# A change to a kernel

A Trainium2 kernel in raw Bass. Each change is traced through the code before it is run; then its result is given, and at the end why.

## The inputs

From the reference program:

~~~python
kernel_name = 'mk_prb_d1_jaxref_r4_9bc277'
~~~

The reference program's inputs, by name, type and shape:

~~~text
L0_attn_inputs: float32 [4, 1024, 256]
L0_attn_W_qkv: float32 [256, 768]
L0_attn_b_qkv: float32 [768]
L0_attn_W_out: float32 [256, 256]
L0_attn_b_out: float32 [256]
L0_ffn_routing_token: float32 [256]
L0_ffn_gamma_light: float32 [256]
L0_ffn_w1_light: float32 [256, 128]
L0_ffn_b1_light: float32 [128]
L0_ffn_w2_light: float32 [128, 256]
L0_ffn_b2_light: float32 [256]
L0_ffn_gamma_heavy: float32 [256]
L0_ffn_w1_heavy: float32 [256, 1024]
L0_ffn_b1_heavy: float32 [1024]
L0_ffn_w2_heavy: float32 [1024, 256]
L0_ffn_b2_heavy: float32 [256]
~~~

## The kernel

This version passes the check below. Parts that the changes do not touch are left out, as marked.

~~~python
from contextlib import ExitStack
import math
import concourse.bass as bass
from concourse import mybir
F32 = mybir.dt.float32
BF16 = mybir.dt.bfloat16
I32 = mybir.dt.int32
ALU = mybir.AluOpType
ACT = mybir.ActivationFunctionType
AX = mybir.AxisListType
P = 128
EPS_LN = 1e-5
# ... lines 13 to 20 left out
ES = 3
# ... lines 22 to 24 left out
CHUNKS = [(qb, k0, min(512, (qb + 1) * P - k0), k0 + 512 >= (qb + 1) * P)
# ... lines 26 to 33 left out
NE = len(EXPS)
EXPS_OF = [sum(1 for task in EXPS if task[0] <= k) for k in range(8)]
PVS = [(kb, h) for kb in range(8) for h in range(kb // 4, 2)]
PVS_OF = [sum(1 for kb, _ in PVS if kb <= k) for k in range(8)]
# ... lines 38 to 47 left out
TENSOR = {"T": 0.95, "MT": 0.12, "OT": 0.95, "R": 0.12, "S": 0.15, "ST": 0.25}
VECTOR = {"R1": 0.68, "MT": 0.25, "OT": 0.75, "S": 0.25, "ST": 0.2, "SMAX": 1.2}
# ... lines 50 to 55 left out
def schedule():
# ... lines 57 to 59 left out
    chains = {
# ... lines 61 to 68 left out
        ("Tensor", "ST"): [("ST",)],
# ... lines 70 to 88 left out
    for kind in ("MT", "OT", "S", "ST"):
# ... lines 90 to 108 left out
    def ready(engine, x):
        kind = x[0]
        if engine == "Tensor":
            if kind == "T":
                return latest(slot_free(), done.get(("landed", ("LQK", x[1]))))
            if kind == "C":
                return latest(slot_free(), done.get(("landed", ("LOAD", x[1], 2))))
# ... lines 116 to 118 left out
            if kind == "E":
                _, q, j = x
                n = NE * q + j - ES
                return latest(0.0 if n < 0 else after(("Scalar", ("E", n // NE, n % NE))),
                              done.get(("landed", ("LM", q, EXPS[j][1][0]))) if EXPS[j][0] == 0 else 0.0)
            if kind == "PV":
                _, q, kb, h = x
                return latest(after(("Pool", ("CAUSAL", q, kb))), done.get(("landed", ("LV", q))),
# ... lines 127 to 135 left out
        if engine == "Vector":
            if kind == "SMAX":
                return done.get(("landed", ("S_IN",)))
            if kind == "R1":
                return after(("Scalar", ("P1",) + x[1:]))
            if kind == "OT":
                return latest(after(("Tensor", x)), 0.0 if x[1] < 2 else done.get(("landed", ("SA", x[1] - 2))))
            if kind == "MT" and x[1]:
                return latest(after(("Tensor", x)), done.get(("landed", ("LM", x[1] - 1, x[2]))))
            return after(("Tensor", x))
        if engine == "Scalar":
            if kind == "P1":
                return latest(after(("Tensor", ("T",) + x[1:])), done.get(("landed", ("STORE", x[1] - 1))) if x[1] > 2 else 0.0)
            if kind == "E":
                _, q, j = x
# ... lines 151 to 181 left out
        if kind == "LOAD":
            return latest(done.get(("landed", ("STORE", x[1]))),
# ... lines 184 to 188 left out
        if kind == "S_OUT":
            return after(("Vector", ("ST",)))
        if kind == "S_IN":
            return done.get(("landed", ("S_OUT",)))
# ... lines 193 to 212 left out
    def takes(engine, x):
# ... lines 214 to 217 left out
        if kind == "C":
            _, _, n, diagonal = CHUNKS[x[3]]
# ... lines 220 to 225 left out
    def backlog(engine, x, start):
        taker = {"C": "Vector", "E": "Scalar"}.get(x[0]) if engine == "Tensor" else None
        return BEHIND * max(0.0, now[taker] - start) if taker else 0.0
    while any(chains.values()):
        best = None
        for engine in ENGINES:
            choice = []
            for (of, _), chain in chains.items():
# ... lines 234 to 243 left out
        start, engine, chain = best
        x = chain.pop(0)
# ... lines 246 to 254 left out
def layer_kernel(nc, x, W_qkv, b_qkv, W_out, b_out, rtok, g_l, w1_l, b1_l, w2_l, b2_l, g_h, w1_h, b1_h, w2_h, b2_h, out):
    B, S, E = x.shape
    T = B * S
    NT = T // P
    QKV = W_qkv.shape[1]
    HEADS = 16
    D = QKV // HEADS // 3
    SLOTS = HEADS
    NQ = T // 256
    HID_L, HID_H = w1_l.shape[1], w1_h.shape[1]
    KE = E // P
    NHC = HID_H // P
# ... lines 267 to 269 left out
    HW = QKV // 2
    W = 6 * D
    xf = x.rearrange("b s e -> (b s) e")
    of = out.rearrange("b s e -> (b s) e")
    order, slots, _ = schedule()
    place = {x: (n % FRONT_SLOTS, n // FRONT_SLOTS) for n, x in enumerate(FIRST)}
    held = [len(FIRST[s::FRONT_SLOTS]) for s in range(FRONT_SLOTS)] + [0] * (MS - FRONT_SLOTS)
    for n, x in enumerate(slots + [("OT", NQ - 1, h) for h in range(2)]):
        place[x] = n % MS, held[n % MS] + n // MS
    for f in range(NQ):
# ... lines 280 to 286 stand in the diff
    beside = FIRST[4:]
# ... lines 288 to 294 stand in the diff
            return ctx.enter_context(nc.sbuf_tensor(name, shape, dt))
        def sem(name):
            return ctx.enter_context(nc.semaphore(name))
        qkv_d = nc.dram_tensor("qkv_d", [T, QKV], F32).ap()
        sa_d = nc.dram_tensor("sa_d", [T, E], F32).ap()
        s_d = nc.dram_tensor("s_d", [T], F32).ap()
        pieces_d = nc.dram_tensor("pieces_d", [NQ, P, 3, 1024], BF16).ap()
        na_d = nc.dram_tensor("na_d", [P, 2], F32).ap()
        ps = ctx.enter_context(nc.psum_tensor("ps", [P, 8, 512], F32))
        psM = ps[:, 0:MS]
        psE = ps[:, MS:MS + ES]
        psO = ps[:, 6:8]
        psT = ps[:, 2:4]
        psA = [ps[:, 4 + 2 * u:6 + 2 * u] for u in range(2)]
# ... lines 309 to 315 left out
        earlier = sb("earlier", [P, P])
        ones = sb("ones", [P, P])
        iota256 = sb("iota256", [P, NUM_HEAVY])
        iota_i = sb("iota_i", [P, NUM_HEAVY], I32)
        tokid_i = sb("tokid_i", [P, 2, NT], I32)
        tokid = sb("tokid", [P, 2, NT], BF16)
        shared = sb("shared", [P, KE * (QKV + 1) + 3 * QKV])
        a0, a1 = KE * (QKV + 1), KE * (QKV + 1) + QKV
        w_qkv = shared[:, 0:a0].rearrange("p (k n) -> p k n", k=KE)
        bias_qkv = shared[:, a0:a1]
        qkvs = shared[:, a1:a1 + 2 * QKV].rearrange("p (b n) -> p b n", b=2)
        w2h = shared[:, 0:NHC * E].rearrange("p (c n) -> p c n", n=E)
        a2 = NHC * E
        wout = shared[:, a2:a2 + KE * E].rearrange("p (k n) -> p k n", n=E)
        w2l = shared[:, a2 + 2 * E:a2 + 3 * E]
        bias_o = shared[:, a2 + 3 * E:a2 + 5 * E].rearrange("p (k n) -> p k n", n=E)
# ... lines 332 to 338 stand in the diff
        gscore = sb("gscore", [P, NSLOT])
        skipped = sb("skipped", [24, 3])
        xr = sb("xr", [P, 2, E])
        bn6 = sb("bn6", [P, NT, 6])
        mv = sb("mv", [P, NT, 2])
        veps = sb("veps", [P, 2, NT])
        halfpow = sb("halfpow", [P, 2, NT])
        roots = sb("roots", [P, 2, NT])
        nrm = sb("nrm", [P, NT])
        rnrm = sb("rnrm", [P, NT])
# ... lines 349 to 354 left out
        QTk = sb("QTk", [P, 3, 4096], BF16)
# ... lines 356 to 380 left out
        found = sb("found", [P, 1], I32)
        candidate = sb("candidate", [P, 3], I32)
        bits = sb("bits", [P, ROUNDS, 3], I32)
        step_up = sb("step_up", [P, 3], I32)
# ... lines 385 to 389 left out
        w1l = sb("w1l", [P, KE, HID_L])
        w1h = sb("w1h", [P, KE, HID_H])
        b1l = sb("b1l", [P, 1])
        b1h = sb("b1h", [P, NHC])
        gl = sb("gl", [P, KE])
        gh = sb("gh", [P, KE])
# ... lines 396 to 403 left out
        idx = sb("idx", [P, NSLOT], I32)
# ... lines 405 to 407 left out
        for kb, region in enumerate(STRIP_AT):
# ... lines 409 to 411 left out
        k_free = QTk[:, 1:3, :].rearrange("p b w -> p (b w)").bitcast(F32)
# ... lines 413 to 417 left out
        xgT = QTk[:, 0, :].bitcast(F32).rearrange("p (k n) -> p k n", k=KE)
# ... lines 419 to 424 left out
        x_in = [sem(f"x_in{g}") for g in range(len(GROUPS))]
        wa_in = sem("wa_in")
        wc_in = sem("wc_in")
# ... lines 428 to 430 left out
        stat_done = sem("stat_done")
# ... lines 432 to 434 left out
        xT_done = sem("xT_done")
        qkv_ps = sem("qkv_ps")
# ... lines 437 to 481 left out
        g_in = [sem(f"g_in{t}") for t in range(NSLOT)]
        gx_done = sem("gx_done")
        gp_done = sem("gp_done")
        gs_done = sem("gs_done")
        gT_ps = sem("gT_ps")
        gT_done = sem("gT_done")
        hh_ps = sem("hh_ps")
        hh_done = sem("hh_done")
        ho_ps = sem("ho_ps")
        hv_half = sem("hv_half")
# ... lines 492 to 505 stand in the diff
        def _(sp):
            xt = xf.rearrange("(t p) e -> p t e", p=P)
            for g, (a, n) in enumerate(GROUPS):
                sp.dma_start(xs[:, a:a + n, :], xt[:, a:a + n, :]).then_inc(x_in[g], 16)
                if g == 0:
# ... lines 511 to 527 stand in the diff
            def load_qk(f):
                if f > 0:
                    s, at = place["T", f - 1, 1]
                    sp.wait_ge(full[s], at + 1)
                for u in range(2):
                    sp.wait_ge(qkv_st[u], 16 * (f + 1))
                for c in range(4):
                    sp.dma_start(qk[:, :, c, :], pm_rows[f:f + 1, :, 8 * c:8 * c + 8, 0:2 * D].rearrange("a p n f -> (a p) n f")
                                 ).then_inc(qk_land, 16)
            def load_v(q):
                if q < 2:
                    sp.wait_ge(dconst, N_DCONST)
                else:
                    sp.wait_ge(pv_done, NPV * (q - 1))
                for u in range(2):
                    sp.wait_ge(qkv_st[u], 16 * (q + 1))
                sp.dma_start(vext[:, q % 2, :, 0:D], pm_rows[q:q + 1, :, :, 2 * D:3 * D].rearrange("a p n f -> (a p) n f")
                             ).then_inc(v_in[q % 2], 16)
# ... lines 546 to 548 left out
            def load_pieces(f, part):
                if part == 0:
                    sp.wait_ge(pieces_st, 16 * (f + 1))
                    if f >= 3:
                        sp.wait_ge(qk_ps, NE * (f - 2))
                rows = pieces_d[f].rearrange("(c y d) k n -> y k d c n", c=4, y=2)
                for n in range(4 * part, 4 * part + 4):
                    y, i = n // len(TERMS), n % len(TERMS)
                    operand = (QTq, QTk)[y][D * i:D * (i + 1), f % 3, :].rearrange("d (c n) -> d c n", c=4)
                    sp.dma_start(operand, rows[y, TERMS[i][y]]).then_inc(qk_in[f % 3], 16)
            def load_m(f, c):
                s, at = place["MT", f, c]
                sp.wait_ge(free[s], at + 1)
                sp.dma_start(QTq[W:W + 3, f % 3, c * 1024:(c + 1) * 1024].rearrange("i (n p) -> i n p", p=P),
# ... lines 563 to 587 stand in the diff
                for h in range(2):
                    s, at = place["OT", q, h]
                    sp.wait_ge(free[s], at + 1)
                dst = sa_d.rearrange("(q n t) (j f) -> q (t j) n f", n=32, t=8, j=SLOTS)
                sp.dma_start(dst[q:q + 1].rearrange("a p n f -> (a p) n f"),
                             pmo[:, q % 2].rearrange("p c n f -> p (c n) f")).then_inc(sa_st[q % 2], 16)
            def store_s():
                s, at = place["ST",]
                sp.wait_ge(free[s], at + 1)
                sp.dma_start(s_d.rearrange("(t p) -> t p", p=P), sT[:, :]).then_inc(s_st, 16)
            def load_s():
# ... lines 599 to 603 left out
            def load_bulk():
                for u in range(2):
                    sp.wait_ge(qkv_st[u], 16 * (NT // 2))
                for dst, src in ((w2l, w2_l), (wout, W_out.rearrange("(k p) n -> p k n", p=P)),
# ... lines 608 to 610 left out
                    sp.dma_start(dst, src).then_inc(wd_in, 16)
            for u in range(2):
                sp.sem_inc(sa_st[u], 16)
            for item in order["Sync"]:
                if item[0] == "LQK":
                    load_qk(item[1])
                elif item[0] == "LV":
                    load_v(item[1])
                elif item[0] == "STORE":
                    store_pieces(item[1])
                elif item[0] == "LOAD":
                    load_pieces(item[1], item[2])
                elif item[0] == "LM":
                    load_m(item[1], item[2])
                elif item[0] == "SA":
                    store_sa(item[1])
                elif item[0] == "S_OUT":
                    store_s()
                elif item[0] == "S_IN":
                    load_s()
                elif item[0] == "BULK":
# ... lines 632 to 635 left out
            def load_c(i, u):
                sp.dma_start(sa_in[:, u], sb3[bass.ds(2 * i + u, 1)].rearrange("a p t e -> (a p) t e")).then_inc(c_in[u], 16)
                sp.dma_start(x_in2[:, u], xb3[bass.ds(2 * i + u, 1)].rearrange("a p t e -> (a p) t e")).then_inc(c_x_in[u], 16)
# ... lines 639 to 646 left out
            sp.dma_start(na_all[:, :, :], na_d.rearrange("(b g) w -> g b w", g=32)[0].partition_broadcast(P),
                         allow_slow_non_contiguous=True).then_inc(na_in, 16)
# ... lines 649 to 651 left out
            def unit(i, u, more=True):
                sp.wait_ge(ob_done, 8 * i + 4 * u + 4)
                sp.dma_start(ob3[bass.ds(2 * i + u, 1)].rearrange("a p t e -> (a p) t e"), ob[:, u]).then_inc(out_st[u], 16)
# ... lines 655 to 663 left out
            sp.wait_ge(out_st[1], 16 * B)
        @block.scalar
        def _(act):
            def normalise(t, u):
                return nc.scalar.activation(xr[:, u, :], xs[:, bass.ds(t, 1), :].rearrange("p a e -> p (a e)"),
                                            ACT.Identity, bias=xshift[:, bass.ds(t, 1)], scale=xscale[:, bass.ds(t, 1)])
            def tile_a(i, u, more=True):
                t = 2 * i + u
                if more:
                    act.wait_ge(group_of, t + 2)
                    if not (isinstance(i, int) and t == 0):
# ... lines 675 to 684 stand in the diff
                act.wait_ge(full[s], at + 1)
                if f > 0:
                    act.wait_ge(pieces_st, 16 * f)
                nc.scalar.activation(pieces[:, 0, h * 512:(h + 1) * 512], psM[:, s, :], ACT.Copy).then_inc(p1_done, 1)
            act.wait_ge(group_of, 1)
            normalise(0, 0).then_inc(xr_done, 1)
            for t in range(NT):
                tile_a(t // 2, t % 2, more=t < NT - 1)
                if t in T_AT:
                    for h in range(2):
                        first_piece(T_AT[t], h)
            def exps(q, j):
# ... lines 697 to 702 left out
                src = psE[:, (NE * q + j) % ES, 0:len(heads) * n].rearrange("p (c n) -> p c n", n=n)
                dst = strip_at[kb][:, heads[0]:heads[-1] + 1, a:a + n]
                nc.scalar.activation(dst, src, ACT.Exp, scale=SCALE).then_inc(exp_done, 1)
            def outputs(q):
# ... lines 707 to 712 left out
                nc.scalar.activation(osb[:, :], psO[:, :, :].rearrange("p h n -> p (h n)"), ACT.Copy).then_inc(osb_done, 1)
# ... lines 714 to 721 left out
            for item in order["Scalar"]:
                if item[0] == "E":
                    exps(item[1], item[2])
                elif item[0] == "P1":
                    first_piece(item[1], item[2])
                elif item[0] == "OUT":
                    outputs(item[1])
                elif item[0] == "RX":
                    route_exp(item[1])
                elif item[0] == "R":
                    route_ln(item[1])
            def hidden(i, u):
                act.wait_ge(h_ps, 2 * i + u + 1)
                if not (isinstance(i, int) and i == 0):
                    act.wait_ge(o_ps, 8 * (i - 1) + 4 * u + 4)
                nc.scalar.activation(hT[:, u, :], psO[:, u, :], ACT.Gelu, bias=b1l[:, 0:1]).then_inc(h_done, 1)
            def unit(i, u, more=True):
                for t in range(4):
                    n = 8 * i + 4 * u + t
                    act.wait_ge(saT_ps, n + 1)
                    if not (isinstance(i, int) and n < 2):
                        act.wait_ge(o_ps, n - 1)
                    nc.scalar.activation(saT[:, t % 2, :], psM[:, t % 2, 0:KE * P], ACT.Copy).then_inc(saT_done, 1)
# ... lines 745 to 754 left out
            for h in range(2):
                for t in range(4):
                    st = 4 * h + t
                    act.wait_ge(gT_ps, st + 1)
                    nc.scalar.activation(xgT[:, :, st * P:(st + 1) * P], psM[:, st % 2, 0:KE * P].rearrange(
                        "p (k n) -> p k n", k=KE), ACT.Copy).then_inc(gT_done, 1)
                for c in range(NHC):
                    m = NHC * h + c
                    act.wait_ge(hh_ps, m + 1)
                    nc.scalar.activation(hidT[:, c, h * 512:(h + 1) * 512], psO[:, m % 2, :], ACT.Gelu,
                                         bias=b1h[:, c:c + 1]).then_inc(hh_done, 1)
# ... lines 766 to 769 left out
        def _(pe):
            pe.wait_ge(consts, 2)
            def transposes_a(i, u):
                t = 2 * i + u
                pe.wait_ge(xr_done, t + 1)
                if not (isinstance(i, int) and i == 0):
                    pe.wait_ge(xT_done, t - 1)
                for k in range(KE):
                    mm = pe.transpose(psT[:, u, k * P:(k + 1) * P], xr[:, u, k * P:(k + 1) * P], ident[:, :])
                mm.then_inc(xT_ps, 1)
            def project(i, u, h):
                t = 2 * i + u
                if h == 0:
                    pe.wait_ge(xT_done, t + 1)
                    if isinstance(i, int) and t == 0:
                        pe.wait_ge(wa_in, 48)
                    if not (isinstance(i, int) and i == 0):
# ... lines 787 to 793 stand in the diff
            def tile_a(i, u):
                transposes_a(i if u == 0 else i + 1, 1 - u)
                project(i, u, 0)
                project(i, u, 1)
            transposes_a(0, 0)
            tile_a(0, 0)
            tile_a(0, 1)
            def ring_item(item):
                s, at = place[item]
                if at > 0:
                    pe.wait_ge(free[s], at)
                kind = item[0]
                if kind == "T":
                    _, f, h = item
                    pe.wait_ge(qk_land, 64 * (f + 1))
                    for b in range(4):
                        mm = pe.transpose(psM[:, s, b * P:(b + 1) * P], qk[:, 4 * h + b].rearrange("p c f -> p (c f)"), ident[:, :])
                elif kind == "C":
                    _, f, c, k = item
# ... lines 813 to 815 left out
                    mm = pe.matmul(psM[:, s, 0:n], QTq[0:W, f % 3, c * 1024 + qb * P:c * 1024 + (qb + 1) * P],
                                   QTk[0:W, f % 3, c * 1024 + k0:c * 1024 + k0 + n], start=True, stop=True)
                elif kind == "MT":
                    _, f, c = item
                    pe.wait_ge(mw_done, 4 * (4 * f + c + 1))
                    mm = pe.transpose(psM[0:24, s, 0:P // 2].bitcast(BF16), mW[:, c, :], identb[:, :])
                elif kind == "OT":
                    _, q, h = item
                    pe.wait_ge(osb_done, q + 1)
                    for b in range(4):
                        mm = pe.transpose(psM[:, s, b * P:(b + 1) * P], osb[:, (4 * h + b) * P:(4 * h + b + 1) * P], ident[:, :])
                elif kind == "R":
                    pe.wait_ge(re_done, item[1] + 1)
                    mm = pe.matmul(psM[:, s, 0:1], blockones[:, :], rsum[:, :], start=True, stop=True)
                elif kind == "S":
                    pe.wait_ge(th, search_steps(item[1]))
                    mm = pe.matmul(psM[:, s, 0:96], blockones[:, :], reach[:, :, :].rearrange("p c n -> p (c n)"),
                                   start=True, stop=True)
                else:
                    mm = pe.transpose(psM[0:NT, s, 0:P], s_tok[:, :], ident[:, :])
                mm.then_inc(full[s], 1)
            for t in range(2, FRONT_FROM):
# ... lines 838 to 841 left out
            def scores(q, j):
# ... lines 843 to 847 left out
                for k, c in enumerate(heads):
                    q0 = c * 1024 + kb * P + a
                    mm = pe.matmul(psE[:, (NE * q + j) % ES, k * n:(k + 1) * n],
                                   QTk[0:W + 3, q % 3, c * 1024 + kb * P:c * 1024 + (kb + 1) * P],
                                   QTq[0:W + 3, q % 3, q0:q0 + n], start=True, stop=True)
                mm.then_inc(qk_ps, 1)
            def product(q, kb, h):
# ... lines 855 to 857 left out
                if kb == 0 and h == 0:
                    pe.wait_ge(v_in[u], 16 * (q // 2 + 1))
                    if q > 0:
                        pe.wait_ge(osb_done, q)
                q0 = max(kb * P, 512 * h)
                n = 512 * (h + 1) - q0
                for c in range(4):
                    mm = pe.matmul(psO[32 * c:32 * c + 32, h, q0 - 512 * h:512], vext[:, u, 8 * c + kb, :],
                                   strip_at[kb][:, c, q0 - kb * P:q0 - kb * P + n],
                                   start=(kb == 0), stop=(kb == 4 * h + 3), skip_group_check=True)
# ... lines 868 to 873 stand in the diff
                items = BESIDE[t]
                for h in range(2):
                    ring_item(items[h])
                    project(t // 2, t % 2, h)
                for item in items[2:]:
                    ring_item(item)
            pe.wait_ge(qkv_done, NT)
            for item in order["Tensor"]:
                if item[0] == "E":
                    scores(item[1], item[2])
                elif item[0] == "PV":
                    product(item[1], item[2], item[3])
                else:
                    ring_item(item)
            def light_hidden(i, u):
                if isinstance(i, int) and i == 0:
# ... lines 890 to 897 stand in the diff
                    mm = pe.matmul(psO[:, u, :], w1l[:, k, :], xrT[:, k, bass.ds(1024 * i + 512 * u, 512)],
                                   start=(k == 0), stop=(k == KE - 1))
                mm.then_inc(h_ps, 1)
            light_hidden(0, 0)
            for h in range(2):
                ring_item(("OT", NQ - 1, h))
            light_hidden(0, 1)
            def transposes_c(i, u, t):
                n = 8 * i + 4 * u + t
                if t == 0:
                    pe.wait_ge(c_in[u], 16 * (i + 1))
                if not (isinstance(i, int) and n < 2):
                    pe.wait_ge(saT_done, n - 1)
                elif n == 0:
# ... lines 912 to 914 left out
                for k in range(KE):
                    mm = pe.transpose(psM[:, t % 2, k * P:(k + 1) * P], sa_in[:, u, t, k * P:(k + 1) * P], ident[:, :])
                mm.then_inc(saT_ps, 1)
            def project_c(i, u, t):
# ... lines 919 to 922 left out
                if not (isinstance(i, int) and n < 2):
# ... lines 924 to 926 left out
                for k in range(KE):
                    mm = pe.matmul(o, saT[:, t % 2, k * P:(k + 1) * P], wout[:, k, :], start=False, stop=(k == KE - 1))
                mm.then_inc(o_ps, 1)
            def unit(i, u, more=True):
                for t in range(4):
                    if t < 3:
                        transposes_c(i, u, t + 1)
                    elif more:
                        transposes_c(i if u == 0 else i + 1, 1 - u, 0)
                    project_c(i, u, t)
                    if t == 0 and more and not (isinstance(i, int) and i == 0 and u == 0):
                        light_hidden(i if u == 0 else i + 1, 1 - u)
            def prefix(out_, flags):
                pe.matmul(out_, earlier[:, :], flags, start=True, stop=False)
                o, f = (y.rearrange("p (b k) -> p b k", k=8) for y in (out_, flags))
                for d in range(1, 8):
                    mm = pe.matmul(o[:, :, d:8], ones[:, :], f[:, :, 0:8 - d], start=False, stop=(d == 7))
                return mm
            def number_slots():
                pe.wait_ge(hot_done, NT)
                for st in range(NSLOT):
                    b, hh = st // 2, st % 2
                    for k in range(8):
                        mm = pe.matmul(psS[:, 384 + 2 * st:386 + 2 * st], hotb[:, 8 * b + k, hh * P:(hh + 1) * P],
                                       tokid[:, :, 8 * b + k], start=(k == 0), stop=(k == 7))
                mm.then_inc(idx_ps, 1)
# ... lines 953 to 955 left out
            pe.wait_ge(consts, N_CONST)
# ... lines 957 to 968 left out
            for h in range(2):
                for t in range(4):
# ... lines 971 to 974 left out
                    elif st == 0:
                        pe.wait_ge(saT_done, NT)
                    for k in range(KE):
                        mm = pe.transpose(psM[:, st % 2, k * P:(k + 1) * P], xgn[:, st, k * P:(k + 1) * P], ident[:, :])
                    mm.then_inc(gT_ps, 1)
                pe.wait_ge(gT_done, 4 * h + 4)
                for c in range(NHC):
# ... lines 982 to 984 left out
                    for k in range(KE):
                        mm = pe.matmul(psO[:, m % 2, :], w1h[:, k, c * P:(c + 1) * P], xgT[:, k, h * 512:(h + 1) * 512],
                                       start=(k == 0), stop=(k == KE - 1))
                    mm.then_inc(hh_ps, 1)
                for t in range(4):
# ... lines 990 to 993 left out
                    else:
                        pe.wait_ge(ob_done, NT)
                    for c in range(NHC):
                        pe.wait_ge(hh_done, NHC * h + c + 1)
                        mm = pe.matmul(o, hidT[:, c, st * P:(st + 1) * P], w2h[:, c, :], start=(c == 0), stop=(c == NHC - 1))
                    mm.then_inc(ho_ps, 1)
        @block.vector
        def _(dve):
            def const(ins):
                ins.then_inc(dconst, 1)
# ... lines 1004 to 1010 stand in the diff
                const(dve.memset(blockones[32 * b:32 * b + 32, 32 * b:32 * b + 32], 1.0))
            def stats(g, n):
                if n == GROUPS[g][0]:
                    dve.wait_ge(x_in[g], 16)
                nc.vector.bn_stats(bn6[:, n, :], xs[:, n, :]).then_inc(bn_done, 1)
                dve.wait_ge(bn_done, 2 * n + 1)
                nc.vector.bn_aggr(mv[:, n, :], bn6[:, n, :]).then_inc(bn_done, 1)
            def invert(g):
                dve.wait_ge(stat_done, ST * g + 5)
                c = slice(GROUPS[g][0], sum(GROUPS[g]))
                nc.vector.reciprocal(rnrm[:, c], nrm[:, c]).then_inc(nrm_inv, 1)
            def evacuate(i, u):
                t = 2 * i + u
                dve.wait_ge(qkv_ps, t + 1)
                if not (isinstance(i, int) and i == 0):
                    dve.wait_ge(qkv_st[u], 16 * i)
                nc.vector.tensor_scalar(s_tok[:, bass.ds(t, 1)], psA[u][:, 1, HW:HW + 1], unscale[:, bass.ds(t, 1)], None,
                                        ALU.mult)
                nc.vector.scalar_tensor_tensor(out=qkvs[:, u, :].rearrange("p (h n) -> p h n", h=2), in0=psA[u][:, :, 0:HW],
                                               scalar=unscale[:, bass.ds(t, 1)],
                                               in1=bias_qkv.rearrange("p (h n) -> p h n", h=2),
                                               op0=ALU.mult, op1=ALU.add).then_inc(qkv_done, 1)
            for g in range(2):
                for t in range(GROUPS[g][1]):
# ... lines 1035 to 1054 stand in the diff
                if kind == "R1":
                    _, f, h = item
                    dve.wait_ge(p1_done, 2 * f + h + 1)
                    if f > 0:
                        dve.wait_ge(piece_done, 4 * (f - 1) + 2 * h + 2)
                    nc.vector.tensor_tensor(r1[:, h, :], psM[:, s, :], pieces[:, 0, h * 512:(h + 1) * 512], ALU.subtract
                                            ).then_inc(free[s], 1)
                    return
                dve.wait_ge(full[s], at + 1)
                if kind == "C":
                    _, f, c, k = item
# ... lines 1066 to 1075 left out
                        for kk in (9, 10, 11):
                            ss, aa = place["C", f, c, kk]
                            dve.wait_ge(free[ss], aa + 1)
                        nc.vector.tensor_reduce(nm[:, c, :], mx[:, c, :, :], AX.X, ALU.max, negate=True).then_inc(nm_done, 1)
                elif kind == "MT":
                    nc.vector.tensor_copy(mT[:, item[2], :], psM[0:24, s, 0:P // 2].bitcast(BF16)).then_inc(free[s], 1)
                elif kind == "S":
                    nc.vector.tensor_reduce(count[:, :], psM[:, s, 0:96].rearrange("p (c n) -> p c n", c=3), AX.X, ALU.add
                                            ).then_inc(free[s], 1)
                elif kind == "OT":
# ... lines 1086 to 1096 stand in the diff
                dve.wait_ge(rden_done, 4 * m + 2 * u + h + 1)
                if h == 0:
                    dve.wait_ge(sa_st[u], 16 * (m + 1))
                nc.vector.tensor_tensor(pmo[:, u, :, 4 * h:4 * h + 4, :].rearrange("p c n d -> p n c d"), o[:, :, :, 0:D],
                                        rden[:, h].unsqueeze(3).to_broadcast([P, 4, 4, D]), ALU.mult).then_inc(free[s], 1)
            for t in range(FRONT_FROM, NT):
                for k, item in enumerate(BESIDE[t]):
                    if k == 2:
                        evacuate((t - 1) // 2, (t - 1) % 2)
                    ring_item(item)
            evacuate(NT // 2 - 1, 1)
# ... lines 1108 to 1144 left out
            def unit(i, u, tiles=range(4)):
                for t in tiles:
                    n = 8 * i + 4 * u + t
                    if t == 0:
                        dve.wait_ge(c_x, 2 * i + u + 1)
                        if not (isinstance(i, int) and i == 0):
# ... lines 1151 to 1154 left out
            def one_hots(b):
                for k in range(8):
                    nc.vector.tensor_scalar(hotb[:, bass.ds(8 * b + k, 1), :].rearrange("p a n -> p (a n)"), iota256[:, :],
                                            slot[:, bass.ds(8 * b + k, 1)], None, ALU.is_equal).then_inc(hot_done, 1)
# ... lines 1159 to 1161 left out
            dve.wait_ge(consts, N_CONST)
# ... lines 1163 to 1180 left out
            def gathered_invert(h):
                dve.wait_ge(gp_done, ST * h + 5)
                nc.vector.reciprocal(rnrm[:, 4 * h:4 * h + 4], nrm[:, 4 * h:4 * h + 4]).then_inc(gx_done, 1)
            def gathered_normalise(h):
                dve.wait_ge(gp_done, ST * (h + 1))
# ... lines 1186 to 1219 left out
        def _(pool):
            def const(ins):
                ins.then_inc(consts, 1)
            const(pool.memset(ident[:, :], 1.0))
            pool.wait_ge(consts, 1)
            const(pool.affine_select(out=ident[:, :], in_=ident[:, :], pattern=[[-1, P]], compare_op=ALU.is_equal,
                                     fill=0.0, base=0, channel_multiplier=1))
            const(pool.memset(halfpow[:, 0, :], -0.5))
            const(pool.memset(halfpow[:, 1, :], 0.5))
            pool.wait_ge(consts, 4)
            const(pool.tensor_copy(identb[:, :], ident[:, :]))
            def factors(a, n, base, done, size):
                var, mean = mv[:, a:a + n, 1], mv[:, a:a + n, 0]
                c = slice(a, a + n)
                def then(ins, k):
                    ins.then_inc(done, 1)
                    pool.wait_ge(done, base + k)
                pool.tensor_scalar(veps[:, 0, c], var, EPS_LN, None, ALU.add).then_inc(done, 1)
                then(pool.tensor_scalar(veps[:, 1, c], var, VAR_FLOOR, None, ALU.max), 2)
                then(pool.tensor_tensor(roots[:, :, c], veps[:, :, c], halfpow[:, :, c], ALU.pow), 3)
                then(pool.tensor_tensor(nrm[:, c], roots[:, 0, c], roots[:, 1, c], ALU.mult), 4)
                then(pool.tensor_scalar(nrm[:, c], nrm[:, c], float(E) ** 0.5, 1e-12, ALU.mult, ALU.max), 5)
                pool.tensor_scalar(unscale[:, c], nrm[:, c], float(E) ** -0.5, None, ALU.mult).then_inc(done, 1)
                pool.wait_ge(*size)
                then(pool.tensor_tensor(xscale[:, c], roots[:, 0, c], rnrm[:, c], ALU.mult), 7)
# ... lines 1245 to 1254 stand in the diff
            pool.wait_ge(consts, 8)
            const(pool.affine_select(out=maskrow[:, 512 - P:512], in_=maskrow[:, 512 - P:512], pattern=[[-1, P]],
                                     compare_op=ALU.is_ge, fill=MASKED, base=0, channel_multiplier=1))
            const(pool.affine_select(out=earlier[:, :], in_=earlier[:, :], pattern=[[1, P]], compare_op=ALU.is_gt,
                                     fill=0.0, base=0, channel_multiplier=-1))
            const(pool.iota(iota_i[:, :], pattern=[[1, NUM_HEAVY]], base=0, channel_multiplier=0))
            const(pool.iota(tokid_i[:, 0, :], pattern=[[1, NT]], base=0, channel_multiplier=0))
            const(pool.iota(tokid_i[:, 1, :], pattern=[[0, NT]], base=0, channel_multiplier=1))
# ... lines 1263 to 1268 stand in the diff
                halves = slice(h * 512, (h + 1) * 512)
                pool.tensor_copy(pieces[:, 1, halves], r1[:, h, :]).then_inc(piece_done, 1)
                pool.wait_ge(piece_done, 4 * f + 2 * h + 1)
                pool.tensor_tensor(pieces[:, 2, halves], r1[:, h, :], pieces[:, 1, halves], ALU.subtract).then_inc(piece_done, 1)
            def maxima(f, c):
                pool.wait_ge(nm_done, 4 * f + c + 1)
                at = 4 * (4 * f + c)
                p = [mWb[:, c, k, :] for k in range(3)]
                pool.tensor_copy(p[0], nm[:, c, :]).then_inc(mw_done, 1)
                pool.wait_ge(mw_done, at + 1)
# ... lines 1279 to 1282 left out
            def search(r):
# ... lines 1284 to 1293 left out
                    then(pool.tensor_scalar(signed[:, :], rs[:, :], sign[:, :], None, ALU.mult), 4)
                else:
                    then(pool.tensor_scalar(step_up[:, :], count[:, :], wanted[:, :], float(1 << (32 - 2 * r)),
                                            ALU.is_ge, ALU.mult), 1)
                    for n in range(3):
                        then(pool.tensor_tensor(found[:, :], found[:, :], step_up[:, n:n + 1], ALU.add), 2 + n)
                if r < ROUNDS - 1:
                    then(pool.tensor_tensor(candidate[:, :], bits[:, r + 1, :], found[:, :].to_broadcast([P, 3]), ALU.add), 5)
                    for n in range(3):
                        pool.tensor_scalar(reach[:, n, :], signed[:, :], candidate[:, n:n + 1].bitcast(F32), None, ALU.is_ge
# ... lines 1304 to 1309 stand in the diff
                    ins = pool.memset(bits[:, n, k:k + 1], b)
            ins.then_inc(th, 1)
            pool.memset(found[:, :], 0).then_inc(th, 1)
            pool.wait_ge(wc_in, 16 * 6)
            for k in range(KE):
                pool.tensor_scalar(w1l[:, k, :], w1l[:, k, :], gl[:, k:k + 1], None, ALU.mult).then_inc(fold_done, 1)
                pool.tensor_scalar(w1h[:, k, :], w1h[:, k, :], gh[:, k:k + 1], None, ALU.mult).then_inc(fold_done, 1)
            pool.wait_ge(dconst, N_DCONST)
            for h in range(2):
                split(1, h)
# ... lines 1320 to 1344 left out
            for item in order["Pool"]:
                if item[0] == "MAX":
                    maxima(item[1], item[2])
                elif item[0] == "CAUSAL":
                    causal(item[1], item[2])
                elif item[0] == "SPLIT":
                    split(item[1], item[2])
                elif item[0] == "RA":
# ... lines 1353 to 1355 left out
                elif item[0] == "ROUTES":
                    routes()
                elif item[0] == "S":
# ... lines 1359 to 1366 left out
            pool.wait_ge(fold_done, N_FOLD)
# ... lines 1368 to 1371 left out
            def gather(h):
                for st in range(4 * h, 4 * h + 4):
                    pool.indirect_dma_start(out=xg[:, st, :], out_offset=None, in_=xf,
                                            in_offset=bass.IndirectOffsetOnAxis(ap=idx[:, st:st + 1], axis=0)).then_inc(g_in[st], 16)
            def gathered_factors(h):
                pool.wait_ge(gx_done, 9 * h + 8)
                factors(4 * h, 4, ST * h, gp_done, (gx_done, 9 * h + 9))
# ... lines 1379 to 1386 left out
            for st in range(NSLOT):
                pool.wait_ge(hv_done, st + 1)
                pool.indirect_dma_start(out=of, out_offset=bass.IndirectOffsetOnAxis(ap=idx[:, st:st + 1], axis=0),
# ... lines 1390 to 1396 left out
def kernel(**inputs):
# ... lines 1398 to 1407 left out
    for i, (shape, dtype) in enumerate(_OUTS):
# ... lines 1409 to 1413 left out
~~~

## The check

Each version is built for the chip and then run in the instruction-level simulator with its race detector on. The run must end, and the outputs must be finite and agree with the reference within bounds. A version can fail by a data race, a semaphore race, a deadlock, NaN or inf, wrong values, a read of memory that it has not written, or a refusal by the build. The simulator fills memory that was never written with NaN and refuses most reads of bytes that still belong to an earlier tile.

## Change 1, to the kernel above

~~~diff
--- before.py
+++ after.py
@@ -280,7 +280,7 @@
         for h in range(2):
             place["R1", f, h] = place["T", f, h]
     ST = 10
-    GROUPS = [(0, 2), (2, 2), (4, 10), (14, 18)]
+    GROUPS = [(0, 2), (2, 2), (4, 4), (8, 8), (16, 16)]
     def search_steps(r):
         return N_SEARCH + 8 * r
     FRONT_FROM = NT // 2
@@ -288,7 +288,7 @@
     cuts = [len(beside) * k // (NT - FRONT_FROM) for k in range(NT - FRONT_FROM + 1)]
     BESIDE = {FRONT_FROM + k: beside[cuts[k]:cuts[k + 1]] for k in range(NT - FRONT_FROM)}
     T_AT = {8: 0, 14: 1}
-    N_DCONST, N_CONST, N_FOLD = 9, 15, 5
+    N_DCONST, N_CONST, N_FOLD = 8, 15, 5
     N_SEARCH = 3
     with ExitStack() as ctx:
         def sb(name, shape, dt=F32):
@@ -332,7 +332,6 @@
         bias_h = shared[:, a2 + 5 * E:a2 + 6 * E]
         rt_row = shared[:, a2 + 6 * E:a2 + 7 * E]
         xrT = sb("xrT", [P, KE, T])
-        xT = sb("xT", [P, 2, KE, P])
         gdot = sb("gdot", [P, NSLOT])
         gu = sb("gu", [P, NSLOT])
         gw = sb("gw", [P, NSLOT])
@@ -492,14 +491,12 @@
         hv_done = sem("hv_done")
         add_st = [sem(f"add_st{t}") for t in range(NSLOT)]
         group_of = sem("group_of")
-        xc_st = [sem(f"xc_st{u}") for u in range(2)]
+        one_rows = sem("one_rows")
         c_x_in = [sem(f"c_x_in{u}") for u in range(2)]
         gn_done = sem("gn_done")
         gu_done = sem("gu_done")
-        def transposed(t, u):
-            if isinstance(t, int) and t >= FRONT_FROM:
-                return xrT[:, :, t * P:(t + 1) * P]
-            return xT[:, u]
+        def transposed(t):
+            return xrT[:, :, t * P:(t + 1) * P]
         pm_rows = qkv_d.rearrange("(q n t) (j f) -> q (t j) n f", n=32, t=8, j=SLOTS)
         block = ctx.enter_context(nc.Block())
         @block.sync
@@ -511,17 +508,15 @@
                     sp.dma_start(w_qkv[:, :, 0:QKV], W_qkv.rearrange("(k p) n -> p k n", p=P)).then_inc(wa_in, 16)
                     sp.dma_start(w_qkv[:, :, QKV:QKV + 1], rtok.rearrange("(k p o) -> p k o", p=P, o=1), allow_slow_non_contiguous=True).then_inc(wa_in, 16)
                     sp.dma_start(bias_qkv, b_qkv.partition_broadcast(P)).then_inc(wa_in, 16)
-            for dst, src in ((w1l[:, :, :], w1_l.rearrange("(k p) n -> p k n", p=P)),
-                             (w1h[:, :, :], w1_h.rearrange("(k p) n -> p k n", p=P)),
-                             (b1l[:, :], b1_l.rearrange("(p o) -> p o", o=1)),
-                             (b1h[:, :], b1_h.rearrange("(k p) -> p k", p=P)),
-                             (gl[:, :], g_l.rearrange("(k p) -> p k", p=P)),
-                             (gh[:, :], g_h.rearrange("(k p) -> p k", p=P))):
-                sp.dma_start(dst, src, allow_slow_non_contiguous=True).then_inc(wc_in, 16)
+            def load_light():
+                for dst, src in ((w1l[:, :, :], w1_l.rearrange("(k p) n -> p k n", p=P)),
+                                 (w1h[:, :, :], w1_h.rearrange("(k p) n -> p k n", p=P)),
+                                 (b1l[:, :], b1_l.rearrange("(p o) -> p o", o=1)),
+                                 (b1h[:, :], b1_h.rearrange("(k p) -> p k", p=P)),
+                                 (gl[:, :], g_l.rearrange("(k p) -> p k", p=P)),
+                                 (gh[:, :], g_h.rearrange("(k p) -> p k", p=P))):
+                    sp.dma_start(dst, src, allow_slow_non_contiguous=True).then_inc(wc_in, 16)
             def store_qkv(i, u):
-                if not (isinstance(i, int) and 2 * i + u >= FRONT_FROM):
-                    sp.wait_ge(xT_done, 2 * i + u + 1)
-                    sp.dma_start(xrT[:, :, bass.ds((2 * i + u) * P, P)], xT[:, u]).then_inc(xc_st[u], 16)
                 sp.wait_ge(qkv_done, 2 * i + u + 1)
                 sp.dma_start(qkv_d.rearrange("(t p) n -> p t n", p=P)[:, bass.ds(2 * i + u, 1), :],
                              qkvs[:, u:u + 1, :]).then_inc(qkv_st[u], 16)
@@ -563,25 +558,26 @@
                              mT[:, c, :]).then_inc(m_in[c], 16)
             for t in range(NT):
                 store_qkv(t // 2, t % 2)
-                if t == 4:
+                if t == 3:
                     load_qk(0)
+                elif t == 5:
+                    load_v(0)
                 elif t == 6:
-                    load_v(0)
+                    load_light()
                 elif t == 9:
                     load_qk(1)
-                elif t == 11:
+                elif t == 10:
                     store_pieces(0)
-                elif t == 12:
-                    for part in range(3):
-                        load_pieces(0, part)
+                elif t in (11, 12, 13):
+                    load_pieces(0, t - 11)
                 elif t == 15:
                     load_v(1)
-                elif t == 17:
+                elif t == 16:
                     store_pieces(1)
+                elif t == 18:
                     load_qk(2)
-                elif t == 19:
-                    for part in range(3):
-                        load_pieces(1, part)
+                elif t in (20, 21, 22):
+                    load_pieces(1, t - 20)
                 elif t in (NT - 6, NT - 4, NT - 2):
                     load_m(0, (t - NT + 6) // 2)
             def store_sa(q):
@@ -675,10 +671,7 @@
                         act.wait_ge(xT_ps, t)
                     normalise(t + 1, 1 - u).then_inc(xr_done, 1)
                 act.wait_ge(xT_ps, t + 1)
-                if not (isinstance(i, int) and (i == 0 or t >= FRONT_FROM)):
-                    act.wait_ge(qkv_ps, t - 1)
-                    act.wait_ge(xc_st[u], 16 * i)
-                nc.scalar.activation(transposed(t, u), psT[:, u, 0:KE * P].rearrange("p (k n) -> p k n", k=KE), ACT.Copy
+                nc.scalar.activation(transposed(t), psT[:, u, 0:KE * P].rearrange("p (k n) -> p k n", k=KE), ACT.Copy
                                      ).then_inc(xT_done, 1)
             def first_piece(f, h):
                 s, at = place["T", f, h]
@@ -787,7 +780,7 @@
                         pe.wait_ge(qkv_done, t - 1)
                 n = HW + h
                 for k in range(KE):
-                    mm = pe.matmul(psA[u][:, h, 0:n], transposed(t, u)[:, k, :], w_qkv[:, k, HW * h:HW * h + n],
+                    mm = pe.matmul(psA[u][:, h, 0:n], transposed(t)[:, k, :], w_qkv[:, k, HW * h:HW * h + n],
                                    start=(k == 0), stop=(k == KE - 1))
                 if h == 1:
                     mm.then_inc(qkv_ps, 1)
@@ -868,6 +861,7 @@
                 mm.then_inc(pv_done, 1)
             pe.wait_ge(dconst, N_DCONST)
             pe.wait_ge(consts, 5)
+            pe.wait_ge(one_rows, 1)
             for t in range(FRONT_FROM, NT):
                 if t < NT - 1:
                     transposes_a((t + 1) // 2, (t + 1) % 2)
@@ -890,8 +884,6 @@
                     pe.wait_ge(osb_done, NQ)
                     pe.wait_ge(fold_done, N_FOLD - 1)
                     pe.wait_ge(wd_in, 16 * 7)
-                    pe.wait_ge(xc_st[0], 16 * (FRONT_FROM // 2))
-                    pe.wait_ge(xc_st[1], 16 * (FRONT_FROM // 2))
                 else:
                     pe.wait_ge(h_done, 2 * (i - 1) + u + 1)
                 for k in range(KE):
@@ -1004,7 +996,6 @@
             const(dve.memset(vext[:, :, :, :], 0.0))
             const(dve.memset(blockones[:, :], 0.0))
             const(dve.memset(mx[:, :, :, :], MASKED))
-            const(dve.memset(QTk[W:W + 3, :, :], 1.0))
             dve.wait_ge(dconst, 2)
             const(dve.memset(vext[:, :, :, D:D + 1], 1.0))
             for b in range(4):
@@ -1035,20 +1026,6 @@
                     stats(g, GROUPS[g][0] + t)
                 invert(g)
             dve.wait_ge(wa_in, 48)
-            rest = [(g, n) for g in (2, 3) for n in range(GROUPS[g][0], sum(GROUPS[g]))]
-            for n in range(GROUPS[2][0], GROUPS[2][0] + 4):
-                stats(*rest.pop(0))
-            for t in range(8):
-                for g, (a, _) in enumerate(GROUPS):
-                    if t == a:
-                        dve.wait_ge(stat_done, ST * (g + 1))
-                evacuate(t // 2, t % 2)
-                for g, n in rest[4 * t:4 * t + 4]:
-                    stats(g, n)
-                if t == 1:
-                    invert(2)
-            invert(3)
-            dve.wait_ge(stat_done, ST * 4)
             def ring_item(item):
                 s, at = place[item]
                 kind = item[0]
@@ -1086,11 +1063,23 @@
                     normalise(item[1] // 2, item[1] % 2, item[2], s)
                 else:
                     nc.vector.tensor_copy(sT[:, :], psM[0:NT, s, 0:P]).then_inc(free[s], 1)
-            for t in range(8, FRONT_FROM - 1):
+            for n in range(4, 8):
+                stats(2, n)
+            later = {1: (8, 9), 2: (10, 11), 3: (12, 13), 4: (14, 15)}
+            later.update({t: (2 * t + 6, 2 * t + 7) for t in range(5, 13)})
+            for t in range(FRONT_FROM - 1):
+                for g, (a, _) in enumerate(GROUPS):
+                    if t == a:
+                        dve.wait_ge(stat_done, ST * (g + 1))
                 evacuate(t // 2, t % 2)
                 if t in T_AT:
                     for h in range(2):
                         ring_item(("R1", T_AT[t], h))
+                for n in later.get(t, ()):
+                    stats(3 if n < 16 else 4, n)
+                if t in (0, 5, 13):
+                    invert({0: 2, 5: 3, 13: 4}[t])
+            dve.wait_ge(stat_done, ST * 5)
             def normalise(m, u, h, s):
                 o = psM[:, s, :].rearrange("p (n c w) -> p n c w", n=4, c=4)
                 nc.vector.reciprocal(rden[:, h], o[:, :, :, D]).then_inc(rden_done, 1)
@@ -1245,10 +1234,13 @@
                 then(pool.tensor_scalar(xscale[:, c], xscale[:, c], float(E) ** 0.5, None, ALU.mult), 8)
                 then(pool.tensor_tensor(xshift[:, c], mean, xscale[:, c], ALU.mult), 9)
                 then(pool.tensor_scalar(xshift[:, c], xshift[:, c], -1.0, None, ALU.mult), 10)
-            for g, (a, n) in enumerate(GROUPS):
+            def group(g):
+                a, n = GROUPS[g]
                 pool.wait_ge(bn_done, 2 * (a + n))
                 factors(a, n, ST * g, stat_done, (nrm_inv, g + 1))
                 pool.sem_inc(group_of, n)
+            for g in range(3):
+                group(g)
             const(pool.memset(maskrow[:, :], 0.0))
             const(pool.memset(earlier[:, :], 1.0))
             const(pool.memset(ones[:, :], 1.0))
@@ -1263,6 +1255,7 @@
             pool.wait_ge(consts, 13)
             const(pool.tensor_copy(iota256[:, :], iota_i[:, :]))
             const(pool.tensor_copy(tokid[:, :, :], tokid_i[:, :, :]))
+            group(3)
             def split(f, h):
                 s, at = place["T", f, h]
                 pool.wait_ge(free[s], at + 1)
@@ -1304,6 +1297,8 @@
                                            ).then_inc(th, 1)
             for h in range(2):
                 split(0, h)
+            group(4)
+            pool.memset(QTk[W:W + 3, :, :].bitcast(I32), 0x3F803F80).then_inc(one_rows, 1)
             for n in range(1, ROUNDS):
                 for k in range(3):
                     b = (k + 1) << (32 - 2 * n) if n > 1 or k == 0 else 0x7F7FFFFF
~~~

### Trace

1. The diff, hunk by hunk.
- `GROUPS` goes from 4 to 5 groups: `x_in`, `stat_done`, `nrm_inv`, `group_of`.
- `N_DCONST` 9 → 8.
- `xT` is removed, and `transposed(t)` always names `xrT[:, :, t*P:(t+1)*P]`.
- `xc_st` is removed and `one_rows` is added.
- Sync: the six `wc_in` loads move into `load_light()`, the `xT`→`xrT` DMA goes, and the front loads move to other `t`.
- Scalar: the waits on `qkv_ps` and `xc_st` go.
- Tensor: `project` reads `xrT`, `pe.wait_ge(one_rows, 1)` is added, and the `xc_st` waits go.
- Vector: the `QTk` memset goes, and stats and inverts are spread over the `t` loop.
- Pool: `group(g)` is placed at three points, and the `QTk[W:W + 3]` memset arrives as `I32`.

2. Sizes. The last group (16, 16) gives NT = 32, so `FRONT_FROM` = 16 and NQ = 4096/256 = 16. `b in range(4)` transposes `qk[:, 4h+b]` of shape (c=4, 2D) into 128 columns, so D = 16, W = 96, QKV = 768, HW = 384 and E = 256. SBUF only shrinks.

3. `dconst` count. After the change Vector has 3 memsets, the `vext` ones column and 4 `blockones` blocks, which is 8 = `N_DCONST`. `dve.wait_ge(dconst, 2)` stood with four increments ahead of it and now has three. Vector is a strict FIFO, so 2 still covers `vext` and `blockones`. The count closes.

4. The new memset. Partitions 96..98 start a quadrant. 4096 bf16 become 2048 int32 per row, which is a 4-byte-aligned SBUF operand and legal for Pool. `0x3F803F80` is two bf16 1.0 values, and the kernel already memsets `bits` (I32) with patterns such as `0x7F7FFFFF`. Does any other writer touch these bytes? `load_pieces` writes rows `D*i..D*(i+1)`, and `load_m` writes `QTq[W:W + 3]`, so neither does. The reader is `scores` (`QTk[0:W + 3]`), which comes after `pe.wait_ge(one_rows, 1)` on Tensor. `k_free` and `xgT` alias `QTk`, but they are written in the later phases, behind Tensor work that follows that wait.

5. `xrT` ordering. Scalar writes tile t once and increments `xT_done`. `project` with h = 0 waits for `xT_done ≥ t+1`, and h = 1 follows it on the same queue. The removed Scalar waits guarded the reuse of the two `xT` slots, and no region is reused now. `light_hidden` lost its `xc_st` waits, but Tensor has already waited for `xT_done ≥ 32` in `project` of tile 31. `psT` reuse keeps `pe.wait_ge(xT_done, t - 1)`.

6. Stats coverage. `stats` waits for `bn_done ≥ 2n+1`, so n must run in order. The order is 0..3, then 4..7, then `later` gives 8..15 at t = 1..4, then t = 5 → (16, 17) up to t = 12 → (30, 31). The `x_in[g]` waits fire at n = 0, 2, 4, 8 and 16, the group starts. The inverts run 0, 1, then 2 at t = 0, 3 at t = 5 and 4 at t = 13, so `nrm_inv` reaches g+1 in order.

7. Vector against Pool, groups 2 and 3. At t = 0, `evacuate` needs `qkv_ps ≥ 1`, which needs `group_of ≥ 2` from group 0. `invert(2)` needs `stat_done ≥ 25`. Pool's `group(2)` has `bn_done ≥ 16` after n = 7, so it reaches 25. At t = 4 Vector waits for `stat_done ≥ 30`, which is reachable after `invert(2)`. `group(3)` needs `bn_done ≥ 32`, reached at t = 4. `invert(3)` at t = 5 needs 35 and gets it. `evacuate(5)` needs Scalar's `tile_a(5)`, which waits for `group_of ≥ 7`, and 8 is available. `tile_a(7)` needs 9, available after `group(3)`. At t = 8, `stat_done ≥ 40` holds.

8. Pool's `split(0, h)` sits between `group(3)` and `group(4)`. It waits on `free[s]` from Vector's R1 at t = 8. R1 needs `p1_done` from Scalar at t = 8, which needs `full[s]` from T(0). T(0) needs `qk_land ≥ 64` from `load_qk(0)`, now at t = 3. That load waits for `qkv_st[u] ≥ 16`, meaning tiles 0 and 1. Frame 0 reads rows q = 0, which are 256 tokens and exactly those two tiles. Nothing in this chain needs group 4.

9. Group 4: is there a cycle? Pool waits for `bn_done ≥ 64` (Vector t = 12), then for `nrm_inv ≥ 5` (Vector t = 13, after `evacuate(13)`).
- `evacuate(13)` needs Tensor's `project` of tile 13. Before it, `tile_a(6, 1)` issues the transposes of tile 14, which need `xr_done ≥ 15`. Scalar gives that in `tile_a(13)` with `group_of ≥ 15`, and 16 is available.
- Scalar first needs `group_of ≥ 17` at t = 15, which is after `invert(4)`.
- `evacuate(13)` also waits for `qkv_st[1] ≥ 96`, the store of tile 11. On Sync, ahead of it are `load_qk(1)` at t = 9 and `store_pieces(0)` at t = 10. The first depends on T(0) and the second on `split(0)`, which precedes `group(4)` on Pool.
- Tile 12's store, behind `load_pieces(0, 0)`, needs `pieces_st ≥ 16` and its own `qkv_done ≥ 13`.
The body of `store_pieces` and Tensor's loop over t = 2..15 are left out. On the printed lines there is no cycle.

10. From t = 14 on. Vector's R1(1) at t = 14 needs Scalar's `first_piece(1)`, which waits for `full` and `pieces_st ≥ 16`, and `piece_done ≥ 2h+2` from `split(0)`. All are met. `dve.wait_ge(stat_done, 50)` is met once `group(4)` ends, and it covers `unscale` for tiles 16..31. The `one_rows` wait on Tensor needs only `group(4)`. Pool's `wc_in ≥ 96` is fed by `load_light()` at t = 6, ahead of any blocking dependency. `store_pieces(1)` at t = 16 needs `split(1)`, which needs R1(1), the folds and `dconst ≥ 8`. Tile 16's store precedes it and needs `evacuate(16)` in iteration 17, with `qkv_st[0] ≥ 128` (tile 14), which is already issued. `evacuate(19)` needs tile 17's store, and that store follows `store_pieces(1)` without depending on later Vector work.

11. Shared DMA semaphores. `load_pieces(0, 0..2)` issues 12 DMAs on `qk_in[0]` at t = 11..13, all before t = 16, and the C items' wait is left out. Frame 1's loads at t = 20..22 end two trips later than before. Could a C item of frame 1 block Vector before tile 22 is evacuated? `load_m(0, c)` at t = 26, 28 and 30 suggests that frame 0 fills `BESIDE`, but `FIRST` is left out. `load_qk(2)` at t = 18 waits for `full` of T(1, 1) before it overwrites `qk`. The `qkv_st[u]` waits of `load_qk` and `load_v` are no higher than the count already issued. A later store on slot u is issued only after `evacuate` has waited for the previous one, so those values are unambiguous, as at t = 3 for tile 1 and tile 3.

12. Weighing. The counts match (8 constants, 64 `bn_done`, 50 `stat_done`, 32 `group_of`), and no cycle forms on the printed lines. The riskiest new access is Pool's memset of `QTk[96:99]`, read by `scores` and closed by `pe.wait_ge(one_rows, 1)`. The tightest ordering is `invert(4)` at t = 13 against Scalar's need at t = 15, and it holds. The remaining risk lies in the unseen `FIRST` list and Tensor's front loop. The version is expected to pass.

Verdict before the run: it passes the check (chance of passing: 80 in 100).

### Result

The version failed with a data race.

~~~text
RaceCondition: Serialization hazard (Pool instruction with Q7 core 0 writing SBUF partitions 96-111 then Pool instruction with Q7 core 6 writing SBUF partitions 96-111): the earlier instruction is Pool instruction #75 and engine Pool is only synchronized with Pool instructions through #74 when the current instruction issues; two Q7 cores both reading, or both writing, the same 16 SBUF partitions at the same time can corrupt data and hang the Pool engine (seen on trn2 hardware). Make the Pool engine wait for the earlier instruction's completion before it issues the current one.
Earlier instruction:
I-11387 :  PL Memset out=[dt.int32@QTk_set+589824:[[6144, 3], [1, 6144]]] mode=Const constant=1065369472  update:S[one_rows]++1
Current instruction:
I-11388 :  PL Memset out=[dt.int32@bits_set+3:[[51, 128], [1, 1]]] mode=Const constant=1073741824 
~~~

## Trying a fix

The message pairs two neighbouring Pool memsets. Instruction #75 (I-11387) is the added `pool.memset(QTk[W:W + 3, ...])`; the current I-11388 is the first `bits` memset after it. Pool's Q7 cores are counted from the operand's start partition. With W = 96, core 0 writes partitions 96-98, inside the block 96-111. `bits` starts at partition 0 and spans 128, so core 6 writes 96-111. Program order does not hold core 6 back; Pool is synchronized only through #74. Before the change Vector wrote these rows. The added increment of `one_rows` is awaited by Tensor, not by Pool. A repair can make Pool wait for #75 before its next instruction. Directly behind the memset is the place: the preceding `factors` ends with its own wait, and no other printed Pool instruction starts off partition 0.

~~~diff
--- before.py
+++ after.py
@@ -1300,4 +1300,5 @@
             group(4)
             pool.memset(QTk[W:W + 3, :, :].bitcast(I32), 0x3F803F80).then_inc(one_rows, 1)
+            pool.wait_ge(one_rows, 1)
             for n in range(1, ROUNDS):
                 for k in range(3):
~~~

Pool now issues the `bits` memset only after the `QTk` memset has completed, so core 0 and core 6 cannot meet on partitions 96-111. `one_rows` has this one increment, already ahead of the wait in Pool's queue, so neither a deadlock nor a second count arises. No storage is added. The remaining risk is a later fault hidden by this one, in the rearranged loads or in left-out Pool code; a pass is likely. Chance of passing: 84 in 100.

The patched version passed the check.

The passing run confirms that the Pool-side wait removes the race, and the check found no further fault; the patched version was not run on a chip. The patch cures the fault and keeps the whole change. It gives up only the overlap of the `QTk` memset with the Pool instructions behind it. Moving that memset back to Vector would also avoid the pair, but would undo part of the change.

## Why change 1 failed

The deciding rule comes from the check's message: two Q7 cores must not both read, or both write, the same 16 SBUF partitions at once, here in two different tensors. The Trainium skill, "GPSIMD Engine Reference", agrees that consecutive Pool instructions do not synchronise the cores. In the passing kernel this memset ran on Vector, and the `bits` memsets followed `split(0, 1)`, whose operands also start at partition 0. The message adds that this can corrupt data and hang the Pool engine, as seen on trn2 hardware.

The trace in hindsight. Step 4 went wrong. It asked "Does any other writer touch these bytes?", cleared `load_pieces`, `load_m` and `scores`, and called the operand "legal for Pool". It assumed that only overlapping bytes conflict, and it did not look at the next Pool instruction. It even cited the `bits` memsets, but only as a precedent for the constant.

The diff prints the `for n in range(1, ROUNDS):` loop straight after the new memset, so the pair could be seen before the run. Step 12 named this memset as the riskiest access but closed it with `pe.wait_ge(one_rows, 1)`, which orders Tensor only.

Step 11 has one slip: the loads of frame 1 were issued at t = 19 before and end at t = 22 now, which is three trips later, not two. That plays no part in the fault. The "2048 int32 per row" of step 4 counts one of the three slots of `QTk`; the message shows 6144 int32 elements in each of the three partitions, which does not matter for the fault either.

To carry over. The Q7 cores are counted from the start partition of the operand. When two Pool compute instructions have operands that start at different partitions, check whether two different cores both read, or both write, the same 16 partitions, even in different tensors. If they do, Pool must have waited for the completion of the earlier instruction before it issues the later one; a wait on the consuming engine does not by itself order them.
